# Router logits computed with the gate weights stationary, stored expert-major, and transposed to token rows before routing

A Trainium2 kernel in raw Bass, reviewed for correctness before it was run.

## The reference

~~~python
import numpy as np
import jax
import jax.numpy as jnp
def _softmax(x, axis=-1):
    return jax.nn.softmax(x, axis=axis)
def _gelu(x):
    return jax.nn.gelu(x, approximate=True)
def _silu(x):
    return jax.nn.silu(x)
def _sigmoid(x):
    return jax.nn.sigmoid(x)
def _layernorm(x, axis=-1, eps=1e-05):
    m = jnp.mean(x, axis=axis, keepdims=True)
    v = jnp.var(x, axis=axis, keepdims=True)
    return (x - m) / jnp.sqrt(v + eps)
def _scatter_add(tgt, idx, src, axis=0):
    return tgt.at[idx].add(src)
def _segment_sum(src, seg, n):
    return jax.ops.segment_sum(src, seg, n)
kernel_name = 'mk_flamingo_gated_d1_seqx_r4_f12157'
def setup_inputs(seed: int=0):
    np.random.seed(seed)
    _w = jnp.asarray
    def _rec_inputs():
        import jax
        import jax.numpy as jnp
        _rk = jax.random.key(seed)
        x = -0.0003929 + 0.9999 * jax.random.normal(jax.random.fold_in(_rk, 1), (4, 512, 512), jnp.float32)
        _lenS = 512 - jax.random.randint(jax.random.fold_in(_rk, 7), (4,), 0, max(1, 512 // 4) + 1, jnp.int32)
        _lenS2 = 64 - jax.random.randint(jax.random.fold_in(_rk, 8), (4,), 0, max(1, 64 // 4) + 1, jnp.int32)
        _ctx_2048P = jax.random.normal(jax.random.fold_in(_rk, 11), (4, 16, 512), jnp.float32)
        _ctx_2048c = jax.random.dirichlet(jax.random.fold_in(_rk, 511), 0.3 * jnp.ones((16,), jnp.float32), (4, 64))
        _ctx_2048t = jnp.einsum('bsk,bkd->bsd', _ctx_2048c, _ctx_2048P)
        _ctx_2048t = _ctx_2048t * jax.lax.rsqrt(jnp.mean(jnp.square(_ctx_2048t)) + 1e-12) * 0.953939
        ctx_2048 = -0.000514642 + 1.00011 * (_ctx_2048t + 0.3 * jax.random.normal(jax.random.fold_in(_rk, 611), (4, 64, 512), jnp.float32))
        _validS = jnp.arange(512)[None, :] < _lenS[:, None]
        _validS2 = jnp.arange(64)[None, :] < _lenS2[:, None]
        _causal = jnp.tril(jnp.ones((512, 512), dtype=bool))
        mask_BxS2_ik0 = jnp.where(jnp.broadcast_to(_validS2[:, :], (4, 64)), 0, 1).astype(jnp.int32)
        _g = jax.random.normal(jax.random.fold_in(_rk, 9001), (2, 1), jnp.float32)
        _g = jnp.sign(_g) * jnp.maximum(jnp.abs(_g), 1.0) + (_g == 0) * 1.0
        g_xattn = _g[0]
        g_ffn = _g[1]
        return (x, ctx_2048, mask_BxS2_ik0, g_xattn, g_ffn)
    x, ctx_2048, mask_BxS2_ik0, g_xattn, g_ffn = _rec_inputs()
    def _L0_xattn_setup():
        import jax, jax.numpy as jnp
        import numpy as np
        import math
        H = 512
        NH = 16
        HD = H // NH
        EPS_LN = 1e-05
        RES_SCALE_MAX = 0.3
        def _nan_clean(x, lim=10000.0):
            return jnp.nan_to_num(x, nan=0.0, posinf=lim, neginf=-lim)
        key = jax.random.key(seed)
        ks = jax.random.split(key, 12)
        B, S, T = (4, 512, 64)
        std = 1.0 / math.sqrt(H)
        return {'hidden_states': jax.random.normal(ks[0], (B, S, H), jnp.float32), 'audio_tokens': jax.random.normal(ks[1], (B, T, H), jnp.float32), 'attention_mask': jax.random.randint(ks[2], (B, T), 0, 2, jnp.int32), 'Wq': jax.random.normal(ks[3], (H, H), jnp.float32) * std, 'bq': jnp.zeros((H,), jnp.float32), 'Wk': jax.random.normal(ks[4], (H, H), jnp.float32) * std, 'bk': jnp.zeros((H,), jnp.float32), 'Wv': jax.random.normal(ks[5], (H, H), jnp.float32) * std, 'bv': jnp.zeros((H,), jnp.float32), 'Wo': jax.random.normal(ks[6], (H, H), jnp.float32) * std, 'bo': jnp.zeros((H,), jnp.float32), 'ln_gamma': jnp.ones((H,), jnp.float32), 'ln_beta': jnp.zeros((H,), jnp.float32), 'residual_scale': jnp.float32(0.05)}
    _L0_xattn_all = _L0_xattn_setup()
    _L0_xattn_in = {k: v for k, v in _L0_xattn_all.items() if k in ('Wq', 'bq', 'Wk', 'bk', 'Wv', 'bv', 'Wo', 'bo', 'ln_gamma', 'ln_beta', 'residual_scale')}
    del _L0_xattn_all
    def _L0_ffn_setup():
        import jax, jax.numpy as jnp
        import numpy as np
        B, S, H, I, E, K = (4, 512, 512, 1024, 8, 2)
        key = jax.random.key(seed)
        k1, k2, k3, k4 = jax.random.split(key, 4)
        return {'hidden_states': jax.random.normal(k1, (B, S, H), dtype=jnp.float32), 'gate_weight': jax.random.normal(k2, (E, H), dtype=jnp.float32) * 0.02, 'gate_up_proj': jax.random.normal(k3, (E, 2 * I, H), dtype=jnp.float32) * 0.02, 'down_proj': jax.random.normal(k4, (E, H, I), dtype=jnp.float32) * 0.02}
    _L0_ffn_all = _L0_ffn_setup()
    _L0_ffn_in = {k: v for k, v in _L0_ffn_all.items() if k in ('gate_weight', 'gate_up_proj', 'down_proj')}
    del _L0_ffn_all
    return {'x': x, 'ctx_2048': ctx_2048, 'mask_BxS2_ik0': mask_BxS2_ik0, 'g_xattn': g_xattn, 'g_ffn': g_ffn, 'L0_xattn_Wq': _L0_xattn_in['Wq'], 'L0_xattn_bq': _L0_xattn_in['bq'], 'L0_xattn_Wk': _L0_xattn_in['Wk'], 'L0_xattn_bk': _L0_xattn_in['bk'], 'L0_xattn_Wv': _L0_xattn_in['Wv'], 'L0_xattn_bv': _L0_xattn_in['bv'], 'L0_xattn_Wo': _L0_xattn_in['Wo'], 'L0_xattn_bo': _L0_xattn_in['bo'], 'L0_xattn_ln_gamma': _L0_xattn_in['ln_gamma'], 'L0_xattn_ln_beta': _L0_xattn_in['ln_beta'], 'L0_xattn_residual_scale': _L0_xattn_in['residual_scale'], 'L0_ffn_gate_weight': _L0_ffn_in['gate_weight'], 'L0_ffn_gate_up_proj': _L0_ffn_in['gate_up_proj'], 'L0_ffn_down_proj': _L0_ffn_in['down_proj']}
def reference(x, ctx_2048, mask_BxS2_ik0, g_xattn, g_ffn, L0_xattn_Wq, L0_xattn_bq, L0_xattn_Wk, L0_xattn_bk, L0_xattn_Wv, L0_xattn_bv, L0_xattn_Wo, L0_xattn_bo, L0_xattn_ln_gamma, L0_xattn_ln_beta, L0_xattn_residual_scale, L0_ffn_gate_weight, L0_ffn_gate_up_proj, L0_ffn_down_proj):
    import jax
    import jax.numpy as jnp
    def _L0_xattn_ref(hidden_states, audio_tokens, attention_mask, Wq, bq, Wk, bk, Wv, bv, Wo, bo, ln_gamma, ln_beta, residual_scale):
        import jax, jax.numpy as jnp
        import numpy as np
        import math
        H = 512
        NH = 16
        HD = H // NH
        EPS_LN = 1e-05
        RES_SCALE_MAX = 0.3
        def _nan_clean(x, lim=10000.0):
            return jnp.nan_to_num(x, nan=0.0, posinf=lim, neginf=-lim)
        B, S, _ = hidden_states.shape
        T = audio_tokens.shape[1]
        hs = _nan_clean(hidden_states).astype(jnp.float32)
        at = _nan_clean(audio_tokens).astype(jnp.float32)
        def proj(x, W, b, L):
            y = x @ W.T + b
            return y.reshape(B, L, NH, HD).transpose(0, 2, 1, 3)
        q = _nan_clean(proj(hs, Wq, bq, S))
        k = _nan_clean(proj(at, Wk, bk, T))
        v = _nan_clean(proj(at, Wv, bv, T))
        scale = max(math.sqrt(HD), 1e-08)
        scores = jnp.einsum('bhsd,bhtd->bhst', q, k) / scale
        scores = jnp.clip(scores, -50.0, 50.0)
        scores = jnp.nan_to_num(scores, nan=0.0, posinf=50.0, neginf=-50.0)
        attend = (attention_mask.astype(jnp.float32) > 0.5)[:, None, None, :]
        scores = jnp.where(attend, scores, -10000.0)
        scores = jnp.clip(scores, -50.0, 50.0)
        probs = jax.nn.softmax(scores, axis=-1)
        probs = jnp.nan_to_num(probs, nan=0.0, posinf=1.0, neginf=0.0)
        probs = probs / (probs.sum(axis=-1, keepdims=True) + 1e-08)
        ctx = jnp.einsum('bhst,bhtd->bhsd', probs, v)
        ctx = ctx.transpose(0, 2, 1, 3).reshape(B, S, H)
        delta = _nan_clean(ctx @ Wo.T + bo)
        rs = jnp.clip(residual_scale, 0.0, RES_SCALE_MAX)
        delta = rs * delta
        mu = delta.mean(axis=-1, keepdims=True)
        var = jnp.mean((delta - mu) ** 2, axis=-1, keepdims=True)
        delta = (delta - mu) / jnp.sqrt(var + EPS_LN) * ln_gamma + ln_beta
        return delta
    def _L0_ffn_ref(hidden_states, gate_weight, gate_up_proj, down_proj):
        import jax, jax.numpy as jnp
        import numpy as np
        B, S, H, I, E, K = (4, 512, 512, 1024, 8, 2)
        b, s, h = hidden_states.shape
        num_experts, top_k = (gate_weight.shape[0], K)
        x = hidden_states.reshape(-1, h)
        router_logits = x @ gate_weight.T
        probs = jax.nn.softmax(router_logits.astype(jnp.float32), axis=-1)
        top_v, top_i = jax.lax.top_k(probs, top_k)
        top_v = top_v / top_v.sum(axis=-1, keepdims=True)
        combine_w = jnp.einsum('tke,tk->te', jax.nn.one_hot(top_i, num_experts, dtype=top_v.dtype), top_v).astype(x.dtype)
        def expert_step(acc, inp):
            gu, dp, w = inp
            gate, up = jnp.split(x @ gu.T, 2, axis=-1)
            hidden = jax.nn.silu(gate) * up
            y = hidden @ dp.T
            return (acc + w[:, None] * y, None)
        out, _ = jax.lax.scan(expert_step, jnp.zeros_like(x), (gate_up_proj, down_proj, combine_w.T))
        return out.reshape(b, s, h)
    x = x + jnp.tanh(g_xattn[0]) * _L0_xattn_ref(_layernorm(x, axis=-1), ctx_2048, mask_BxS2_ik0, L0_xattn_Wq, L0_xattn_bq, L0_xattn_Wk, L0_xattn_bk, L0_xattn_Wv, L0_xattn_bv, L0_xattn_Wo, L0_xattn_bo, L0_xattn_ln_gamma, L0_xattn_ln_beta, L0_xattn_residual_scale)
    x = x + jnp.tanh(g_ffn[0]) * _L0_ffn_ref(_layernorm(x, axis=-1), L0_ffn_gate_weight, L0_ffn_gate_up_proj, L0_ffn_down_proj)
    return x
_drawn_inputs = setup_inputs
def setup_inputs(seed=0):
    import zlib
    import numpy as np
    out = dict(_drawn_inputs(seed))
    spreads = {'L0_xattn_bq': (0.0, 0.272),
     'L0_xattn_bk': (0.0, 0.8),
     'L0_xattn_bv': (0.0, 0.1),
     'L0_xattn_bo': (0.0, 0.1),
     'L0_xattn_ln_gamma': (1.0, 0.2),
     'L0_xattn_ln_beta': (0.0, 0.1)}
    factors = {}
    for name, (base, spread) in spreads.items():
        noise = np.random.default_rng([zlib.crc32(name.encode()), seed]).standard_normal(out[name].shape)
        drawn = base * np.exp(spread * noise) if base else spread * noise
        out[name] = jnp.asarray(drawn.astype(out[name].dtype))
    for name, factor in factors.items():
        out[name] = (out[name] * factor).astype(out[name].dtype)
    return out
~~~

## The kernel before

This version passed the check below.

Parts that the change does not touch are left out, as marked.

~~~python
import concourse.bass as bass
from concourse import mybir
from contextlib import ExitStack
ALU = mybir.AluOpType
ACT = mybir.ActivationFunctionType
AX = mybir.AxisListType
F32 = mybir.dt.float32
F32R = mybir.dt.float32r
I32 = mybir.dt.int32
F16 = mybir.dt.float16
P = 128
H = 512
KC = H // P
NB = 4
S = 512
TT = S // P
NT = NB * TT
TOK = NB * S
T = 64
CT = (NB + 1) * T
NH, HD = 16, 32
PAIRS = NH // 2
E = 8
I = 1024
TOPK = 2
GU = 4
DH = 2
PW = 4 * 512
IC = I // P
MAXT = TOK * TOPK // P + E - 1
V_ORDER = (3, 0, 1, 2)
SLOTT = MAXT + 1
EPS = 1e-5
INV_SCALE = float(HD) ** -0.5
CLIP = 50.0 / INV_SCALE
NEG_BIG = -3.0e38
HW = H + E
def flamingo_gated_block(nc, x, ctx_t, mask, w_attn, b_cols, b_rows, gates, gate_t, w_exp, out):
    st = ExitStack()
    with st:
        def sb(name, shape, dt=F32, scope=st):
            return scope.enter_context(nc.sbuf_tensor(name, shape, dt))
        def sem(name):
            return st.enter_context(nc.semaphore(name))
        bank = [st.enter_context(nc.psum_tensor(f"bank{i}", [P, 512], F32)) for i in range(8)]
        h_dram = nc.dram_tensor("h_rows", [TOK + P, HW], F32).ap()
        h_rows = h_dram.rearrange("(n p) d -> n p d", p=P)[:, :, 0:H]
        h_cw = h_dram.rearrange("(n p) d -> p n d", p=P)[:, 0:NT, H:HW]
        pad_cw = h_dram.rearrange("(n p) d -> n p d", p=P)[NT][:, H:HW]
        out_rows = out.rearrange("(n p) d -> n p d", p=P)
        x_b = x.rearrange("(b t p) d -> b p t d", p=P, t=TT)
        ident = sb("ident", [P, P])
        logits = sb("logits", [P, NT, E])
        gate_w = sb("gate_w", [P, KC, E])
        gsc = sb("gsc", [P, 3])
        tg = sb("tg", [P, 3])
        slot_idx = sb("slot_idx", [P, SLOTT], I32)
        w_cur = sb("w_cur", [P, 1])
        tile_tab = sb("tile_tab", [P, SLOTT, 4], I32)
        n_tiles = sb("n_tiles", [P, 4], I32)
        iota_e = sb("iota_e", [P, NT, E])
        iota_e2 = sb("iota_e2", [P, NT, E])
        iota_n = sb("iota_n", [P, E, 16])
        iota_tile = sb("iota_tile", [P, SLOTT], F16)
        iota_p = sb("iota_p", [P, P], F16)
        tok1 = sb("tok1", [P, NT], F16)
        pidx = sb("pidx", [P, 1])
        tri = sb("tri", [P, E, E])
        upper = sb("upper", [P, P], F16)
        ones = sb("ones", [P, P], F16)
        pa = ExitStack()
# ... lines 72 to 93 left out
        ex_lo = sb("ex_lo", [P, 2, S], F32R, pa)
        ht = sb("ht", [P, 2, KC, P], F32, pa)
        k_all = sb("k_all", [P, KC, NB * T], F32, pa)
        v_all = sb("v_all", [P, NB + 1, H], F32, pa)
# ... lines 98 to 130 left out
        pe_ = ExitStack()
        raw = sb("raw", [P, GU + DH, PW], F32, pe_)
        g_hi = sb("g_hi", [P, GU, KC, 512], F32R, pe_)
        g_lo = sb("g_lo", [P, GU, KC, 512], F32R, pe_)
        dn_hi = sb("dn_hi", [P, DH, 4, H], F32R, pe_)
        dn_lo = sb("dn_lo", [P, DH, 4, H], F32R, pe_)
        xg = sb("xg", [P, HW + 1], F32, pe_)
        gt_hi = sb("gt_hi", [P, KC, P], F32R, pe_)
        gt_lo = sb("gt_lo", [P, KC, P], F32R, pe_)
        silu = sb("silu", [P, GU, 256], F32, pe_)
        hid = sb("hid", [P, GU, 256], F32, pe_)
        hd_hi = sb("hd_hi", [P, IC, P], F32R, pe_)
        hd_lo = sb("hd_lo", [P, IC, P], F32R, pe_)
        y_sb = sb("y_sb", [P, H], F32, pe_)
        g_idx = sb("g_idx", [P, 1], I32, pe_)
        s_idx = sb("s_idx", [P, 1], I32, pe_)
        pr = ExitStack()
        NE3, NE4, OH4 = [P, NT, E], [P, TOPK, NT, E], [P, TOPK, NT, SLOTT]
        eq = sb("eq", NE3, F32, pr)
        tmp3 = sb("tmp3", NE3, F32, pr)
        lg2 = sb("lg2", NE3, F32, pr)
        oh = sb("oh", NE4, F32, pr)
        sel = sb("sel", [P, NT + 1, E], F16, pr)
        cw = sb("cw", NE3, F32, pr)
        m1 = sb("m1", [P, NT, 1], F32, pr)
        m2 = sb("m2", [P, NT, 1], F32, pr)
        i1 = sb("i1", [P, NT, 1], F32, pr)
        wk = sb("wk", [P, TOPK, NT], F32, pr)
        wden = sb("wden", [P, NT], F32, pr)
        prod = sb("prod", NE4, F32, pr)
        rank = sb("rank", [P, TOPK, NT], F32, pr)
        rank_i = sb("rank_i", [P, TOPK, NT], I32, pr)
        tile_i = sb("tile_i", [P, TOPK, NT], I32, pr)
        place_i = sb("place_i", [P, TOPK, NT], I32, pr)
        tile_f = sb("tile_f", [P, TOPK, NT], F16, pr)
        place_f = sb("place_f", [P, TOPK, NT], F16, pr)
        base_f = sb("base_f", [P, TOPK, NT], F32, pr)
# ... lines 168 to 181 left out
        def f32(ap):
            return ap.bitcast(F32)
        wload = [sem(f"attn_weights{w}_loaded") for w in range(4)]
        cload, xload, rload, crload, setup = (sem(n) for n in
# ... lines 186 to 197 left out
        pair_mm, o_ev, den_c, den_r, r_h, r_l, r_mm, o_nd, o_h, o_l = (sem(n) for n in
            ("pair_product", "context_copied", "sums_copied", "sums_inverted", "inverse_hi", "inverse_lo",
             "inverse_spread", "context_normalised", "o_hi_done", "o_lo_done"))
        d_mm, d_ready, dstats, dmean, dvar, drstd, dgam, xb_done, x1_done = (sem(n) for n in
            ("delta_product", "delta_scaled", "delta_stats", "delta_mean", "delta_var", "delta_rstd",
             "delta_gamma", "x_with_beta", "x1_done"))
        hstats, hmean, hvar, hrstd, h_done = (sem(n) for n in ("h_stats", "h_mean", "h_var", "h_rstd", "h_done"))
        h_tr, h_ev, lg_mm, lg_done = (sem(n) for n in ("h_transposed", "h_evacuated", "logits_product", "logits_done"))
        x1_store, h_store, pad_store = sem("x1_stored"), sem("h_stored"), sem("pad_rows_stored")
        rt, rt_pool, rt_act, rt_pe = (sem(n) for n in ("routing_vector", "routing_pool", "routing_act", "routing_product"))
        slots, cw_ready, cw_store, w_next = sem("slots_ready"), sem("combine_weights_ready"), sem("combine_weights_stored"), sem("slot_weights_copied")
        tables = sem("tables_ready")
# ... lines 210 to 217 left out
        def product3(eng, psum, a_hi, a_lo, b_hi, b_lo, n=KC, first=True, last=True):
            for k in range(n):
                for j, (a, b) in enumerate(((a_hi, b_hi), (a_hi, b_lo), (a_lo, b_hi))):
                    mm = eng.matmul(psum, a(k), b(k), start=(first and k == 0 and j == 0),
                                    stop=(last and k == n - 1 and j == 2))
            return mm
        weight_halves = ((wk_hi[:, :, :], wk_lo[:, :, :]), (wv_hi[:, :, :], wv_lo[:, :, :]),
                         (w_hi[:, 0, :, :], w_lo[:, 0, :, :]), (w_hi[:, 1, :, :], w_lo[:, 1, :, :]))
        def h_bank(t, tail):
            return bank[t % 2 + (4 if tail and t >= 2 else 0)]
        def v_heads(n, q, g):
            v = v_all[g * T:g * T + T, bass.ds(n + 1 - g, 1), :].rearrange("p o (m a d) -> p (o m) a d", m=KC, a=4)
            return v[:, :, 2 * q + g, :]
        def plain(eng):
            eng.wait_ge(wload[0], 16)
        @block.sync
        def _(sp):
# ... lines 235 to 270 left out
            sp.wait_ge(h_store, 16 * (NT + TT))
            sp.wait_ge(lg_done, TT + NT)
            for p in range(GU, GU + DH):
                sp.dma_start(raw[:, p, :], w_exp[0, p]).then_inc(raw_in[p], 16)
# ... lines 275 to 285 left out
        def _(pool):
            pool.memset(ident[:, :], 0.0).then_inc(setup, 1)
            pool.wait_ge(setup, 1)
            pool.affine_select(out=ident[:, :], in_=ident[:, :], compare_op=ALU.not_equal, fill=1.0,
# ... lines 290 to 383 left out
            with pool.Fori(0, used) as g:
# ... lines 385 to 387 left out
                pool.wait_ge(w_next, g + 1)
                pool.tensor_copy(g_idx[:, :], slot_idx[:, bass.ds(g + 1, 1)]).then_inc(idx_g, 1)
                plain(pool)
                pool.wait_ge(idx_g, g + 1)
                gather()
                plain(pool)
                pool.wait_ge(y_ready, g + 2)
                pool.tensor_copy(s_idx[:, :], slot_idx[:, bass.ds(g, 1)]).then_inc(idx_s, 1)
                plain(pool)
                pool.wait_ge(idx_s, g + 1)
                pool.indirect_dma_start(out=out[:, :],
                                        out_offset=bass.IndirectOffsetOnAxis(ap=s_idx[:, 0:1], axis=0),
                                        in_=y_sb[:, :], in_offset=None,
                                        compute_op=ALU.add).then_inc(scat, 16)
# ... lines 402 to 406 left out
        def _(dve):
            dve.sem_inc(hd_l, 2)
            dve.sem_inc(lg_done, TT)
            dve.wait_ge(crload, 16)
            dve.wait_ge(c_h, 1)
            dve.tensor_tensor(c_lo[:, :, :], c_raw[:, :, :], f32(c_hi[:, :, :]), ALU.subtract).then_inc(c_l, 1)
            def split_weight(w):
                hi, lo = (a.rearrange("p k n -> p (k n)") for a in weight_halves[w])
                dve.wait_ge(w_hi_done, w + 1)
                dve.tensor_tensor(lo, raw[:, w, :], f32(hi), ALU.subtract).then_inc(w_lo_done, 1)
            def ln_statistics(n, tiles=range(TT)):
                for t in tiles:
                    if t == 0:
                        dve.wait_ge(xload, (n + 1) * 16)
                    bn = dve.bn_stats(st_a[:, t, :], xs[:, t, :])
                if TT - 1 not in tiles:
                    return
                bn.then_inc(ln_stats, 1)
                plain(dve)
# ... lines 426 to 440 left out
            def k_low(n):
                for g in range(4):
                    r = slice(g * HD, g * HD + HD)
                    c = slice((g % 2) * T, (g % 2) * T + T)
                    dve.wait_ge(k_h, n * 4 + g + 1)
                    dve.tensor_tensor(kbd_lo[r, :, c], k_all[r, :, bass.ds(n * T, T)], f32(kbd_hi[r, :, c]),
                                      ALU.subtract).then_inc(k_l, 1)
            def v_low(n):
# ... lines 449 to 467 left out
            def update(n, t):
                dve.wait_ge(h_store, (n + 1) * 16 * TT)
                dve.wait_ge(d_mm, n * TT + t + 1)
                dve.scalar_tensor_tensor(out=dh[:, t, :], in0=bank[2 + t % 2][:, :], scalar=tg[:, 2:3],
                                         in1=rows[:, 1, :], op0=ALU.mult, op1=ALU.add).then_inc(d_ready, 1)
                dve.wait_ge(d_ready, n * TT + t + 1)
                dve.bn_stats(st6[:, t, :], dh[:, t, :]).then_inc(dstats, 1)
                plain(dve)
# ... lines 476 to 482 left out
                dve.wait_ge(dgam, n * TT + t + 1)
                dve.wait_ge(drstd, n * TT + t + 1)
                dve.wait_ge(xb_done, n * TT + t + 1)
                dve.scalar_tensor_tensor(out=xr[:, t, :], in0=dh[:, t, :], scalar=rs[:, t:t + 1],
                                         in1=xr[:, t, :], op0=ALU.mult, op1=ALU.add).then_inc(x1_done, 1)
                dve.wait_ge(x1_done, n * TT + t + 1)
                dve.bn_stats(st6h[:, t, :], xr[:, t, :]).then_inc(hstats, 1)
                plain(dve)
                dve.wait_ge(hstats, n * TT + t + 1)
                dve.bn_aggr(mvh[:, t, :], st6h[:, t, :]).then_inc(hmean, 1)
                dve.wait_ge(hmean, n * TT + t + 1)
                dve.tensor_scalar(veh[:, t:t + 1], mvh[:, t, 1:2], EPS, None, ALU.add).then_inc(hvar, 1)
            def normalised(n, t):
                dve.wait_ge(hrstd, n * TT + t + 1)
                dve.tensor_scalar(dh[:, t, :], xr[:, t, :], mvh[:, t, 0:1], rsh[:, t:t + 1],
                                  ALU.subtract, ALU.mult).then_inc(h_done, 1)
            def keep_logits(n, t, tail=False):
                dve.wait_ge(lg_mm, n * TT + t + 1)
                dve.tensor_copy(logits[:, bass.ds(n * TT + t, 1), :],
                                h_bank(t, tail)[:, 0:E].unsqueeze(1)).then_inc(lg_done, 1)
            def batch(b, back, front):
                for s in range(PAIRS + 1):
                    if s < PAIRS:
                        dve.wait_ge(s_mm, b * PAIRS + s + 1)
                        if s >= 2 or back:
                            dve.wait_ge(s_exp, b * PAIRS + s - 1)
                        dve.tensor_scalar(sc[:, s % 2, :], bank[4 + s % 2][:, :], lim[:, bass.ds(b, 1)], -CLIP,
                                          ALU.min, ALU.max).then_inc(s_clip, 1)
                    if s == 0:
                        if back:
                            normalise(b - 1, 0)
                            normalise(b - 1, 1)
                        q_low(b, 2)
                        if back:
                            v_low(b)
                            normalise(b - 1, 2)
                            normalise(b - 1, 3)
                        q_low(b, 3)
# ... lines 521 to 556 left out
            for h in range(2):
                dve.tensor_tensor(k_all[:, 2 * h:2 * h + 2, :], bank[6 + h][:, :].rearrange("p (k t) -> p k t", k=2),
                                  bcol[:, 1, 2 * h:2 * h + 2].unsqueeze(2).to_broadcast([P, 2, NB * T]),
                                  ALU.add).then_inc(kv_sb, 1)
            def v_bias(i, places):
# ... lines 562 to 594 left out
                if t >= 2:
                    normalised(NB - 1, t - 2)
            for t in range(TT):
                keep_logits(NB - 1, t, tail=True)
            def split_lo(dst, hi, p, done):
                dve.tensor_tensor(dst.rearrange("p k n -> p (k n)"), raw[:, p, :],
                                  f32(hi.rearrange("p k n -> p (k n)")), ALU.subtract).then_inc(done, 1)
            def first_gu(p):
                dve.wait_ge(gu_hi, p + 1)
                split_lo(g_lo[:, p, :, :], g_hi[:, p, :, :], p, gu_split)
            step = [0]
            def link(ins):
                step[0] += 1
                ins.then_inc(rt, 1)
                dve.wait_ge(rt, step[0])
            def bc(ap):
                return ap.to_broadcast(NE3)
            dve.wait_ge(rt_pool, 12)
            dve.wait_ge(lg_done, TT + NT)
            def choose(c, lg, m):
                link(dve.tensor_reduce(m[:, :, 0], lg, AX.X, ALU.max))
                link(dve.tensor_tensor(eq[:, :, :], lg, bc(m[:, :, :]), ALU.is_equal))
                link(dve.scalar_tensor_tensor(out=tmp3[:, :, :], in0=eq[:, :, :], scalar=-float(E),
                                              in1=iota_e[:, :, :], op0=ALU.mult, op1=ALU.add))
                link(dve.tensor_reduce(i1[:, :, 0], tmp3[:, :, :], AX.X, ALU.min))
                link(dve.tensor_tensor(oh[:, c, :, :], iota_e2[:, :, :], bc(i1[:, :, :]), ALU.is_equal))
            choose(0, logits[:, :, :], m1)
            link(dve.scalar_tensor_tensor(out=lg2[:, :, :], in0=oh[:, 0, :, :], scalar=NEG_BIG,
                                          in1=logits[:, :, :], op0=ALU.mult, op1=ALU.add))
            choose(1, lg2[:, :, :], m2)
            link(dve.tensor_tensor(wk[:, 1, :], m2[:, :, 0], m1[:, :, 0], ALU.subtract))
            diff_step[0] = step[0]
            dve.memset(sel[:, NT, :], 0.0)
            link(dve.tensor_tensor(sel[:, 0:NT, :], oh[:, 0, :, :], oh[:, 1, :, :], ALU.add))
            sel_step[0] = step[0]
            dve.wait_ge(rt_act, 1)
            link(dve.tensor_scalar(wden[:, :], wk[:, 1, :], 1.0, None, ALU.add))
            link(dve.reciprocal(wk[:, 0, :], wden[:, :]))
            link(dve.tensor_scalar(wk[:, 0, :], wk[:, 0, :], tg[:, 1:2], None, ALU.mult))
            link(dve.tensor_tensor(wk[:, 1, :], wk[:, 1, :], wk[:, 0, :], ALU.mult))
            link(dve.tensor_tensor(prod[:, :, :, :], oh[:, :, :, :], wk[:, :, :].unsqueeze(3).to_broadcast(NE4), ALU.mult))
            link(dve.tensor_tensor(cw[:, :, :], prod[:, 0, :, :], prod[:, 1, :, :], ALU.add))
            dve.sem_inc(cw_ready, 1)
            dve.wait_ge(rt_pe, 1)
            link(dve.tensor_tensor(prod[:, :, :, :], oh[:, :, :, :],
                                   bank[0][:, 0:NT * E].rearrange("p (t e) -> p t e", e=E).unsqueeze(1).to_broadcast(NE4),
                                   ALU.mult))
            link(dve.tensor_reduce(rank[:, :, :], prod[:, :, :, :], AX.X, ALU.add))
            link(dve.tensor_copy(rank_i[:, :, :], rank[:, :, :]))
            link(dve.tensor_scalar(place_i[:, :, :], rank_i[:, :, :], P - 1, None, ALU.bitwise_and))
            link(dve.tensor_copy(place_f[:, :, :], place_i[:, :, :]))
            link(dve.tensor_tensor(cmp_n[:, :, :], bank[0][:, NT * E:(NT + 1) * E].unsqueeze(2).to_broadcast([P, E, 16]),
                                   iota_n[:, :, :], ALU.is_gt))
            link(dve.tensor_reduce(tl[:, :, 0], cmp_n[:, :, :], AX.X, ALU.add))
            link(dve.tensor_scalar(tl[:, :, 0], tl[:, :, 0], 1.0, None, ALU.max))
            link(dve.tensor_tensor(trm[:, :, :], tri[:, :, :],
                                   tl[:, :, 0].unsqueeze(1).to_broadcast([P, E, E]), ALU.mult))
            link(dve.tensor_reduce(tend[:, :, 0], trm[:, :, :], AX.X, ALU.add))
            link(dve.tensor_tensor(base[:, :], tend[:, :, 0], tl[:, :, 0], ALU.subtract))
            link(dve.tensor_tensor(prod[:, :, :, :], oh[:, :, :, :],
                                   base[:, :].unsqueeze(1).unsqueeze(1).to_broadcast(NE4), ALU.mult))
            link(dve.tensor_reduce(base_f[:, :, :], prod[:, :, :, :], AX.X, ALU.add))
            link(dve.tensor_scalar(tile_i[:, :, :], rank_i[:, :, :], 7, None, ALU.logical_shift_right))
            link(dve.tensor_copy(tile_f[:, :, :], tile_i[:, :, :]))
            link(dve.tensor_tensor(tile_f[:, :, :], tile_f[:, :, :], base_f[:, :, :], ALU.add))
            for c in range(TOPK):
                link(dve.tensor_tensor(oh_tile[:, c, :, :], iota_tile[:, :].unsqueeze(1).to_broadcast([P, NT, SLOTT]),
                                       tile_f[:, c, :].unsqueeze(2).to_broadcast([P, NT, SLOTT]), ALU.is_equal))
                link(dve.tensor_tensor(tok_tile[:, c, :, :], oh_tile[:, c, :, :],
                                       tok1[:, :].unsqueeze(2).to_broadcast([P, NT, SLOTT]), ALU.mult))
                link(dve.tensor_tensor(oh_place[:, c, :, :], iota_p[:, :].unsqueeze(1).to_broadcast([P, NT, P]),
                                       place_f[:, c, :].unsqueeze(2).to_broadcast([P, NT, P]), ALU.is_equal))
                token_step[c] = step[0]
            dve.wait_ge(rt_pe, 2)
            link(dve.tensor_copy(tv[:, :], bank[2][:, 0:SLOTT]))
            link(dve.tensor_scalar(tz[:, :], tv[:, :], 0.0, pidx[:, 0:1], ALU.is_equal, ALU.mult))
            link(dve.scalar_tensor_tensor(out=tz[:, :], in0=tv[:, :], scalar=-1.0, in1=tz[:, :],
                                          op0=ALU.add, op1=ALU.add))
            link(dve.tensor_copy(slot_idx[:, :], tz[:, :]))
            dve.sem_inc(slots, 1)
            link(dve.tensor_tensor(ind[:, :, :], iota_tile[:, :].unsqueeze(1).to_broadcast([P, E, SLOTT]),
                                   tend[:, :, :].to_broadcast([P, E, SLOTT]), ALU.is_ge))
            link(dve.tensor_reduce(tabf[:, :, 0], ind[:, 0:E - 1, :].rearrange("p e n -> p n e"), AX.X, ALU.add))
            link(dve.memset(tabf[:, :, 1:4], 0.0))
            link(dve.tensor_tensor(tabf[:, 0:SLOTT - 1, 1], tabf[:, 1:SLOTT, 0], tabf[:, 0:SLOTT - 1, 0], ALU.subtract))
            link(dve.tensor_copy(tabf[:, 1:SLOTT, 2], tabf[:, 0:SLOTT - 1, 1]))
            link(dve.memset(tabf[:, 0:1, 2:3], 1.0))
            link(dve.tensor_copy(tile_tab[:, :, :], tabf[:, :, :]))
            link(dve.tensor_copy(n_tiles[:, 0:1], tend[:, E - 1, :]))
            dve.sem_inc(tables, 1)
            first_gu(0)
            dve.wait_ge(gt_h, 1)
# ... lines 687 to 692 left out
            with dve.Fori(0, used) as g:
                expert = dve.value_load(tile_tab[0:1, bass.ds(g, 1), 0:1].rearrange("p a b -> p (a b)"), min_val=0, max_val=E - 1)
                last = dve.value_load(tile_tab[0:1, bass.ds(g, 1), 1:2].rearrange("p a b -> p (a b)"), min_val=0, max_val=1)
                first = dve.value_load(tile_tab[0:1, bass.ds(g, 1), 2:3].rearrange("p a b -> p (a b)"), min_val=0, max_val=1)
                def hidden_lo(p):
                    dve.wait_ge(hd_h, g * GU + p + 1)
# ... lines 699 to 730 left out
        def _(act):
# ... lines 732 to 734 left out
            act.dma_start(gsc[:, :], gates.partition_broadcast(P)).then_inc(cload, 16)
            act.dma_start(gate_w[:, :, :], gate_t).then_inc(cload, 16)
            act.dma_start(rows[:, :, :], b_rows.partition_broadcast(P)).then_inc(cload, 16)
            act.wait_ge(crload, 16)
            act.activation(c_hi[:, :, :], c_raw[:, :, :], ACT.Copy).then_inc(c_h, 1)
            def split_weight(w):
                act.wait_ge(wload[w], 16)
                hi = weight_halves[w][0].rearrange("p k n -> p (k n)")
                act.activation(hi, raw[:, w, :], ACT.Copy).then_inc(w_hi_done, 1)
            def normalise_x(n, tiles=range(TT)):
                act.wait_ge(ln_bias, n + 1)
                for t in tiles:
                    act.activation(hs[:, t, :], xs[:, t, :], ACT.Identity, scale=rs_a[:, t:t + 1],
                                   bias=nm_a[:, t:t + 1]).then_inc(hs_done, 1)
# ... lines 749 to 756 left out
            def k_high(n):
                for g in range(4):
                    r = slice(g * HD, g * HD + HD)
                    act.activation(kbd_hi[r, :, (g % 2) * T:(g % 2) * T + T], k_all[r, :, bass.ds(n * T, T)],
                                   ACT.Copy).then_inc(k_h, 1)
            def v_high(n):
# ... lines 763 to 766 left out
            def o_high(n, m):
                act.wait_ge(o_nd, n * KC + m + 1)
                act.activation(o_hi[:, m, :], o_n[:, m % 2, :], ACT.Copy).then_inc(o_h, 1)
            def h_copy(n, t, tail=False):
                act.wait_ge(h_tr, n * TT + t + 1)
                if tail and t >= 2:
                    act.wait_ge(lg_mm, n * TT + t - 1)
                act.activation(ht[:, t % 2, :, :].rearrange("p k n -> p (k n)"), h_bank(t, tail)[:, :],
                               ACT.Copy).then_inc(h_ev, 1)
            def batch(b, back, front):
# ... lines 777 to 846 left out
            h_copy(NB - 1, 2, tail=True)
            h_copy(NB - 1, 3, tail=True)
            first_gu(2)
            act.wait_ge(rt, diff_step[0])
# ... lines 851 to 858 left out
            with act.Fori(0, used) as g:
                expert = act.value_load(tile_tab[0:1, bass.ds(g, 1), 0:1].rearrange("p a b -> p (a b)"), min_val=0, max_val=E - 1)
                last = act.value_load(tile_tab[0:1, bass.ds(g, 1), 1:2].rearrange("p a b -> p (a b)"), min_val=0, max_val=1)
                first = act.value_load(tile_tab[0:1, bass.ds(g, 1), 2:3].rearrange("p a b -> p (a b)"), min_val=0, max_val=1)
                def hidden_hi(p):
                    act.wait_ge(hd_tr, g * GU + p + 1)
# ... lines 865 to 895 left out
                act.wait_ge(y_ready, g + 2)
                act.activation(w_cur[:, :], xg[:, bass.ds(expert + last + H, 1)], ACT.Copy).then_inc(w_next, 1)
        @block.tensor
        def _(pe):
            pe.sem_inc(y_ready, 1)
            pe.wait_ge(setup, 12)
            def x_transposes(n, chunks=range(KC)):
                pe.wait_ge(hs_done, n * TT + TT)
                for k in chunks:
                    if k >= 2:
                        pe.wait_ge(xt_l, n * KC + k - 1)
                    for t in range(TT):
                        tr = pe.transpose(bank[k % 2][:, t * P:(t + 1) * P], hs[:, t, k * P:(k + 1) * P], ident[:, :])
                    tr.then_inc(xt_tr, 1)
            def q_product(n, m):
                if m == 0:
# ... lines 912 to 924 left out
            def pv(b, s, back):
# ... lines 926 to 938 left out
                for a, e_ in enumerate((ex_hi, ex_lo)):
                    mm = pe.matmul(bank[7][:, :], hsel[:, at:at + P], e_[:, j, :],
                                   start=(s == 0 and a == 0), stop=(s == PAIRS - 1 and a == 1))
                mm.then_inc(pair_mm, 1)
            def spread(n, m):
                if m == 0:
                    pe.wait_ge(r_l, n + 1)
                    pe.wait_ge(lg_done, n * TT + TT)
                if m >= 2:
                    pe.wait_ge(o_nd, n * KC + m - 1)
                for a, r_ in enumerate((r_hi, r_lo)):
                    mm = pe.matmul(bank[m % 2][:, :], bsel[:, m, :, :].rearrange("p a d -> p (a d)"), r_[:, :],
                                   start=(a == 0), stop=(a == 1))
                mm.then_inc(r_mm, 1)
            def o_product(n, t):
                if t >= 2:
                    pe.wait_ge(d_ready, n * TT + t - 1)
                for k in range(KC):
                    if t == 0:
                        pe.wait_ge(o_l, n * KC + k + 1)
                    mm = product3(pe, bank[2 + t % 2][:, :],
                                  lambda _: o_hi[:, k, t * P:(t + 1) * P], lambda _: o_lo[:, k, t * P:(t + 1) * P],
                                  lambda _: w_hi[:, 1, k, :], lambda _: w_lo[:, 1, k, :],
                                  n=1, first=(k == 0), last=(k == KC - 1))
                mm.then_inc(d_mm, 1)
            def h_transposes(n, t, tail=False):
                pe.wait_ge(h_done, n * TT + t + 1)
                if t >= 2 and not tail:
                    pe.wait_ge(lg_done, n * TT + TT + t - 1)
                for k in range(KC):
                    tr = pe.transpose(h_bank(t, tail)[:, k * P:(k + 1) * P], dh[:, t, k * P:(k + 1) * P], ident[:, :])
                tr.then_inc(h_tr, 1)
            def router(n, t, tail=False):
                pe.wait_ge(h_ev, n * TT + t + 1)
                for k in range(KC):
                    mm = pe.matmul(h_bank(t, tail)[:, 0:E], ht[:, t % 2, k, :], gate_w[:, k, :],
                                   start=(k == 0), stop=(k == KC - 1))
                mm.then_inc(lg_mm, 1)
            def batch(b, back, front):
                for s in range(PAIRS + 1):
                    if s < PAIRS:
                        scores(b, s)
                    if s == 0:
                        pe.wait_ge(q_l, b * KC + 1)
                        q_product(b, 2)
                        if back:
                            spread(b - 1, 0)
                            spread(b - 1, 1)
                        pe.wait_ge(q_l, b * KC + 2)
                        q_product(b, 3)
                        if back:
                            spread(b - 1, 2)
                            spread(b - 1, 3)
                    if s == 4:
# ... lines 993 to 1003 left out
                    if s in (6, 7) and front:
                        if back:
                            pe.wait_ge(d_ready, b * TT + s - 7)
                        q_product(b + 1, s - 6)
                    if s >= 6 and back:
                        router(b - 1, s - 6)
                    if s in (5, 6) and back:
                        if front:
                            pe.wait_ge(xt_l, b * KC + KC + s - 2)
                        else:
                            pe.wait_ge(lg_done, b * TT)
                    if s >= 5 and back:
                        h_transposes(b - 1, s - 5)
# ... lines 1017 to 1022 left out
            for m in range(KC):
                mm = product3(pe, bank[6 + m // 2][:, (m % 2) * NB * T:(m % 2 + 1) * NB * T],
                              lambda k: wk_hi[:, k, m * P:(m + 1) * P], lambda k: wk_lo[:, k, m * P:(m + 1) * P],
                              lambda k: c_hi[:, k, 0:NB * T], lambda k: c_lo[:, k, 0:NB * T])
            mm.then_inc(kv_mm, 1)
            pe.wait_ge(w_lo_done, 2)
            for i, n in enumerate(V_ORDER):
# ... lines 1030 to 1034 left out
            pe.wait_ge(w_lo_done, 3)
            pe.wait_ge(kv_sb, 5)
            q_product(0, 0)
            pe.wait_ge(kv_sb, 6)
            q_product(0, 1)
            pe.wait_ge(kv_sb, 2 + NB + 1)
            batch(0, False, True)
            with pe.Fori(1, NB - 1) as b:
                batch(b, True, True)
            batch(NB - 1, True, False)
            for m in range(KC):
                spread(NB - 1, m)
            for t in range(TT):
                o_product(NB - 1, t)
            for t in range(TT):
                h_transposes(NB - 1, t, tail=True)
                if t >= 1:
                    router(NB - 1, t - 1, tail=True)
            router(NB - 1, TT - 1, tail=True)
            pe.wait_ge(rt_pool, 12)
            pe.wait_ge(rt, sel_step[0])
            selv = sel[:, :, :].rearrange("p t e -> p (t e)")
            width = (NT + 1) * E
            pe.matmul(bank[0][:, 0:width], upper[:, :], selv, start=True, stop=False, skip_group_check=True)
            for s in range(1, NT + 1):
                mm = pe.matmul(bank[0][:, s * E:width], ones[:, :], selv[:, 0:width - s * E],
                               start=False, stop=(s == NT), skip_group_check=True)
            mm.then_inc(rt_pe, 1)
            for c in range(TOPK):
                pe.wait_ge(rt, token_step[c])
                for t in range(NT):
                    mm = pe.matmul(bank[2][:, 0:SLOTT], oh_place[:, c, t, :], tok_tile[:, c, t, :],
                                   start=(c == 0 and t == 0), stop=(c == TOPK - 1 and t == NT - 1))
            mm.then_inc(rt_pe, 1)
            pe.wait_ge(tables, 1)
            def slot_rows(n):
                pe.wait_ge(gath, n * 16 + 16)
                for k in range(KC):
                    tr = pe.transpose(bank[6][:, k * P:(k + 1) * P], xg[:, k * P:(k + 1) * P], ident[:, :])
                tr.then_inc(gt_tr, 1)
            slot_rows(0)
            used = pe.value_load(n_tiles[0:1, 0:1], min_val=1, max_val=MAXT)
            with pe.Fori(0, used) as g:
                expert = pe.value_load(tile_tab[0:1, bass.ds(g, 1), 0:1].rearrange("p a b -> p (a b)"), min_val=0, max_val=E - 1)
                def hidden_t(p):
                    pe.wait_ge(hid_done, g * GU + p + 1)
                    pe.wait_ge(hd_l, g * GU + p + 1)
                    for c in range(2):
                        tr = pe.transpose(bank[4 + p % 2][:, c * P:(c + 1) * P], hid[:, p, c * P:(c + 1) * P], ident[:, :])
                    tr.then_inc(hd_tr, 1)
                def down(c):
                    if c % 2 == 0:
# ... lines 1087 to 1089 left out
                    if c == 0:
                        pe.wait_ge(y_ready, g + 1)
                    mm = product3(pe, bank[7][:, :], lambda k: hd_hi[:, c, :], lambda k: hd_lo[:, c, :],
                                  lambda k: dn_hi[:, c // 4, c % 4, :], lambda k: dn_lo[:, c // 4, c % 4, :],
                                  n=1, first=(c == 0), last=(c == IC - 1))
                    if c == IC - 1:
                        mm.then_inc(y_mm, 1)
                pe.wait_ge(gt_l, g + 1)
                for p in range(GU):
# ... lines 1099 to 1113 left out
def kernel(x, ctx_2048, mask_BxS2_ik0, g_xattn, g_ffn, L0_xattn_Wq, L0_xattn_bq, L0_xattn_Wk, L0_xattn_bk,
# ... lines 1115 to 1119 left out
    def c(a):
        return np.ascontiguousarray(np.asarray(a))
    def by_rows(w):
        return np.asarray(w).T.reshape(-1, P, w.shape[0]).transpose(1, 0, 2)
    mask = np.tile(np.asarray(mask_BxS2_ik0).T, (2, 1))
    ctx_t = np.asarray(ctx_2048)[[0, 1, 2, 3, 0]].transpose(2, 0, 1).reshape(KC, P, CT).transpose(1, 0, 2)
# ... lines 1126 to 1132 left out
    w_exp = np.concatenate([gu.reshape(E, GU, P, PW), dn.reshape(E, DH, P, PW)], axis=1)
    ins = dict(x=np.asarray(x).reshape(TOK, H), ctx_t=ctx_t, mask=mask, w_attn=w_attn, b_cols=b_cols,
               b_rows=b_rows, gates=gates, gate_t=gate_t, w_exp=w_exp)
    nc = bacc.Bacc("TRN2", target_bir_lowering=False, num_devices=1)
    arrays, aps = {}, {}
    for name, a in ins.items():
        arrays[f"in_{name}"] = c(a)
        aps[name] = nc.dram_tensor(f"in_{name}", a.shape, mybir.dt.from_np(a.dtype), kind="ExternalInput").ap()
    out = nc.dram_tensor("out_rows", [TOK + P, H], F32, kind="ExternalOutput").ap()
    flamingo_gated_block(nc, out=out, **aps)
    r = run_bass_kernel_spmd(nc, [arrays], core_ids=[0])
    return r.results[0]["out_rows"][:TOK].reshape(NB, S, H)
~~~

## The change

The router product swaps its operands. `gate_w` becomes the 8-column stationary operand and the transposed hidden tile `ht` streams past it, so each tile yields an `[E, P]` block that is kept in a persistent `logits_t`. The tensor engine transposes the sixteen blocks side by side into bank 3. The vector engine then copies them into a routing-scope `logits` in the old token-major layout, so the rest of the routing stays as it was with its `rt_pe` waits moved up by one.

~~~diff
--- before.py
+++ after.py
@@ -49,9 +49,9 @@
         pad_cw = h_dram.rearrange("(n p) d -> n p d", p=P)[NT][:, H:HW]
         out_rows = out.rearrange("(n p) d -> n p d", p=P)
         x_b = x.rearrange("(b t p) d -> b p t d", p=P, t=TT)
         ident = sb("ident", [P, P])
-        logits = sb("logits", [P, NT, E])
+        logits_t = sb("logits_t", [E, TOK])
         gate_w = sb("gate_w", [P, KC, E])
         gsc = sb("gsc", [P, 3])
         tg = sb("tg", [P, 3])
         slot_idx = sb("slot_idx", [P, SLOTT], I32)
@@ -145,8 +145,9 @@
         g_idx = sb("g_idx", [P, 1], I32, pe_)
         s_idx = sb("s_idx", [P, 1], I32, pe_)
         pr = ExitStack()
         NE3, NE4, OH4 = [P, NT, E], [P, TOPK, NT, E], [P, TOPK, NT, SLOTT]
+        logits = sb("logits", NE3, F32, pr)
         eq = sb("eq", NE3, F32, pr)
         tmp3 = sb("tmp3", NE3, F32, pr)
         lg2 = sb("lg2", NE3, F32, pr)
         oh = sb("oh", NE4, F32, pr)
@@ -497,10 +498,10 @@
                 dve.tensor_scalar(dh[:, t, :], xr[:, t, :], mvh[:, t, 0:1], rsh[:, t:t + 1],
                                   ALU.subtract, ALU.mult).then_inc(h_done, 1)
             def keep_logits(n, t, tail=False):
                 dve.wait_ge(lg_mm, n * TT + t + 1)
-                dve.tensor_copy(logits[:, bass.ds(n * TT + t, 1), :],
-                                h_bank(t, tail)[:, 0:E].unsqueeze(1)).then_inc(lg_done, 1)
+                dve.tensor_copy(logits_t[:, bass.ds((n * TT + t) * P, P)],
+                                h_bank(t, tail)[0:E, 0:P]).then_inc(lg_done, 1)
             def batch(b, back, front):
                 for s in range(PAIRS + 1):
                     if s < PAIRS:
                         dve.wait_ge(s_mm, b * PAIRS + s + 1)
@@ -609,9 +610,10 @@
                 dve.wait_ge(rt, step[0])
             def bc(ap):
                 return ap.to_broadcast(NE3)
             dve.wait_ge(rt_pool, 12)
-            dve.wait_ge(lg_done, TT + NT)
+            dve.wait_ge(rt_pe, 1)
+            link(dve.tensor_copy(logits[:, :, :], bank[3][:, 0:NT * E].rearrange("p (t e) -> p t e", e=E)))
             def choose(c, lg, m):
                 link(dve.tensor_reduce(m[:, :, 0], lg, AX.X, ALU.max))
                 link(dve.tensor_tensor(eq[:, :, :], lg, bc(m[:, :, :]), ALU.is_equal))
                 link(dve.scalar_tensor_tensor(out=tmp3[:, :, :], in0=eq[:, :, :], scalar=-float(E),
@@ -634,9 +636,9 @@
             link(dve.tensor_tensor(wk[:, 1, :], wk[:, 1, :], wk[:, 0, :], ALU.mult))
             link(dve.tensor_tensor(prod[:, :, :, :], oh[:, :, :, :], wk[:, :, :].unsqueeze(3).to_broadcast(NE4), ALU.mult))
             link(dve.tensor_tensor(cw[:, :, :], prod[:, 0, :, :], prod[:, 1, :, :], ALU.add))
             dve.sem_inc(cw_ready, 1)
-            dve.wait_ge(rt_pe, 1)
+            dve.wait_ge(rt_pe, 2)
             link(dve.tensor_tensor(prod[:, :, :, :], oh[:, :, :, :],
                                    bank[0][:, 0:NT * E].rearrange("p (t e) -> p t e", e=E).unsqueeze(1).to_broadcast(NE4),
                                    ALU.mult))
             link(dve.tensor_reduce(rank[:, :, :], prod[:, :, :, :], AX.X, ALU.add))
@@ -664,9 +666,9 @@
                                        tok1[:, :].unsqueeze(2).to_broadcast([P, NT, SLOTT]), ALU.mult))
                 link(dve.tensor_tensor(oh_place[:, c, :, :], iota_p[:, :].unsqueeze(1).to_broadcast([P, NT, P]),
                                        place_f[:, c, :].unsqueeze(2).to_broadcast([P, NT, P]), ALU.is_equal))
                 token_step[c] = step[0]
-            dve.wait_ge(rt_pe, 2)
+            dve.wait_ge(rt_pe, 3)
             link(dve.tensor_copy(tv[:, :], bank[2][:, 0:SLOTT]))
             link(dve.tensor_scalar(tz[:, :], tv[:, :], 0.0, pidx[:, 0:1], ALU.is_equal, ALU.mult))
             link(dve.scalar_tensor_tensor(out=tz[:, :], in0=tv[:, :], scalar=-1.0, in1=tz[:, :],
                                           op0=ALU.add, op1=ALU.add))
@@ -967,12 +969,17 @@
                     pe.wait_ge(lg_done, n * TT + TT + t - 1)
                 for k in range(KC):
                     tr = pe.transpose(h_bank(t, tail)[:, k * P:(k + 1) * P], dh[:, t, k * P:(k + 1) * P], ident[:, :])
                 tr.then_inc(h_tr, 1)
+            def logits_by_token(tiles):
+                for t in tiles:
+                    pe.wait_ge(lg_done, TT + t + 1)
+                    tr = pe.transpose(bank[3][:, t * E:(t + 1) * E], logits_t[:, t * P:(t + 1) * P], ident[0:E, 0:E])
+                return tr
             def router(n, t, tail=False):
                 pe.wait_ge(h_ev, n * TT + t + 1)
                 for k in range(KC):
-                    mm = pe.matmul(h_bank(t, tail)[:, 0:E], ht[:, t % 2, k, :], gate_w[:, k, :],
+                    mm = pe.matmul(h_bank(t, tail)[0:E, 0:P], gate_w[:, k, :], ht[:, t % 2, k, :],
                                    start=(k == 0), stop=(k == KC - 1))
                 mm.then_inc(lg_mm, 1)
             def batch(b, back, front):
                 for s in range(PAIRS + 1):
@@ -1049,9 +1056,12 @@
             for t in range(TT):
                 h_transposes(NB - 1, t, tail=True)
                 if t >= 1:
                     router(NB - 1, t - 1, tail=True)
+            pe.wait_ge(d_ready, NT)
+            logits_by_token(range(NT - TT))
             router(NB - 1, TT - 1, tail=True)
+            logits_by_token(range(NT - TT, NT)).then_inc(rt_pe, 1)
             pe.wait_ge(rt_pool, 12)
             pe.wait_ge(rt, sel_step[0])
             selv = sel[:, :, :].rearrange("p t e -> p (t e)")
             width = (NT + 1) * E
~~~

## The check

The check is the build for the chip, then a run in the instruction-level simulator with its race detector on. The run must end, and the outputs must be finite and agree with the reference within bounds. The ways it can end:

A. it passes
B. a data race: two accesses to the same memory (SBUF, PSUM or DRAM) that nothing orders, a PSUM bank conflict among them
C. a semaphore race: a wait that different increments can meet, or an increment or clear that is not ordered with a wait and can change what the wait sees
D. deadlock or hang: instructions wait on each other for ever, whether the build finds the cycle, the simulator stops, or the run times out
E. NaN or inf turns up in an output or on the way
F. wrong values: finite, but they differ from the reference by more than the check allows
G. a read of memory that was never written or still holds another tile's data, or an access out of bounds
H. the build refuses the kernel: no space, an operand or instruction that the hardware rules do not allow, or a check of the builder such as low-precision accumulation
I. the chip stops the program with an error

## The review, before the run

**Layout.** `pe.matmul(h_bank(t, tail)[0:E, 0:P], gate_w[:, k, :], ht[:, t % 2, k, :])` contracts 128 rows and gives out[e, token], 8 by 128. `keep_logits` writes it at columns `(n * TT + t) * P`. The sixteen tiles fill 16 × 128 = 2048 = TOK columns, so no byte of `logits_t` is read unwritten. The transpose takes 8 partitions by 128 columns with `ident[0:E, 0:E]` and lands in `bank[3][:, t * E:(t + 1) * E]`. The copy's `"p (t e) -> p t e"` view restores logits[p, t, e]. Only eight rows enter the contraction, so no unwritten partition can bring in a NaN.

**Bank 3.** Its last writers are `o_product(NB - 1, 1)` and `o_product(NB - 1, 3)`, read by `update`. `update` runs 16 times with one `d_ready` increment each, so `pe.wait_ge(d_ready, NT)` covers the last read. The wait cannot hang, because `h_transposes(NB - 1, 3)` already needed `h_done` 16, which follows it. After the transposes, the only reader is the first `link` of the routing. PE then waits for `rt` at `sel_step[0]`, so later use of the bank comes after that read.

**PSUM bits.** By the Trainium skill's PSUM page, a starting write clears bits, not data. Sixteen transposes packed into one bank therefore keep their values, as the existing four-per-bank transposes do. The router's four matmuls form one closed group in `h_bank`, after `h_ev` shows that the old contents were copied out.

**lg_done.** It starts at TT = 4 and gains 16. Tile t waits for 4 + t + 1. Tiles 0–11 need at most 16, which `spread(NB - 1, 0)` has already required. Tiles 12–15 need 17–20 and come after the final `router`, so `keep_logits` can supply them. DVE's tail copies need only `lg_mm`, so there is no cycle.

**logits_t.** DVE writes it and PE reads it after the matching count. While PE reads tiles 0–11, DVE writes only columns from 1536 upward.

**rt_pe and rt.** There are three PE increments: logits, ranks, tokens. The DVE waits are 1, 2 and 3 in that order. The extra `link` shifts `diff_step`, `sel_step` and `token_step`, but these are recorded rather than fixed, and ACT and PE are traced after DVE. PE reaches increment 1 without needing `rt`, so no circular wait arises.

**Dropped DVE wait.** `rt_pe` ≥ 1 follows PE's wait for `lg_done` 20. The first write into the routing scope, which may reuse attention memory, therefore still follows all `keep_logits` copies.

**Aliasing.** The attention and expert scopes start at the same shifted base, so their relative overlap is unchanged. Only routing buffers move, by 512 bytes.

**Numerics.** The product stays plain fp32 over the same four chunks. A transpose through an identity is exact in fp32, so top-2 choices should change only on ties near rounding.

**Space, the least trusted place.** `logits_t` reserves 2048 × 4 = 8192 bytes on every partition although it uses eight. The persistent set becomes about 12.4 KB. Expert buffers take about 172.1 KB, and routing about 22.5 KB with the unseen shapes inferred from use. The sum is about 207 KB with padding, against about 208 KiB usable by the skill's SBUF page. The margin is about 6 KB.

The attention phase loses 7,680 bytes net, and its full list is not shown. Estimating the steady-state buffers gives roughly 194 KiB against about 195 KiB available. It probably fits, but this is the one suspicion no visible line closes.

Chances: A 79%, B 4%, C 1%, D 2%, E 1%, F 3%, G 1%, H 8%, I 1%.

Forecast: A.

## The result

The version passed the check.

## Which parts matter

Each of these was run through the same check:

- the change without its part at lines 613 to 613 (from `dve.wait_ge(lg_done, TT + NT)`) of the kernel before: read memory that it had not written, or went out of bounds ("RuntimeError: Attempt to read data for sbuf tensor logits (id: 97) accessed memory that's potentially conflicting with /   - xs (line 42, ")
- the change without its part at lines 638 to 668 (from `dve.wait_ge(rt_pe, 1)`) of the kernel before: failed with a data race ("PsumBankConflict: PSUM bank conflict (core 0): DVE READ(bank0) and the earlier PE WRITE(bank0) both use PSUM bank 0, partitions 0-31, and nothing orders them: the earlier instruction is PE instruction #993 and engine DVE is only synchronized with PE instructions through #976. Two engines may not access one 2048-byte PSUM bank within the same 32-partition quadrant at the same time, reads included and whether or not their bytes overlap (here partitions 0-127 on PE and 0-127 on DVE): the bank is one single-ported RAM per partition and the hardware does not ")

## Why

The change moves one hand-over. Logits used to be copied to token rows tile by tile. Now they stay expert-major, PE transposes them, and DVE copies them once. Four places carry the risk.

**Filling the new `logits`.** It now lives in the routing scope `pr`, which is laid over older buffers. Only `link(dve.tensor_copy(logits[:, :, :], bank[3][:, 0:NT * E]...))` fills it, and `dve.wait_ge(rt_pe, 1)` stands before that copy. The run with this part left out decides: the tool refused a read of `logits` as "potentially conflicting with" `xs`. So the buffer overlaps at least the attention buffer `xs` (the printed message breaks off there), and without the copy `choose` would read foreign bytes.

Writing over `xs` is safe too. ACT's `normalise_x` reads `xs` and raises `hs_done`. PE waits for that count in `x_transposes`, and PE raises `rt_pe` only afterwards.

**Renumbered `rt_pe` waits.** PE raises `rt_pe` three times: after the last logits transpose, after the rank matmuls into bank 0, and after the token matmuls into bank 2. DVE waits for 1, 2 and 3 in that order.

The run with the old numbers kept ended in a PSUM bank conflict. DVE read bank 0 while it was "only synchronized with PE instructions through #976", and the conflicting write was #993. The gap of 17 equals the rank group of 1 + 16 matmuls, if the waits between are not counted. A wait for 1 is met by the logits transposes and says nothing of the ranks. The tool stopped there, so the wait for 3 before bank 2 was not shown separately; the same count argues for it.

**Bank 3.** `update` reads banks 2 and 3 and raises `d_ready` sixteen times, which `pe.wait_ge(d_ready, NT)` covers. That wait may be redundant. `h_transposes(NB - 1, 3)` already needs `h_done` 16, and DVE passes its own `d_ready` waits before reaching that point. Not run.

The transposes write disjoint 8-column slices. The Trainium skill's PSUM page says a starting write clears written bits and not data, and that several transposes may share a bank because nothing accumulates.

**`lg_done` and the split of the transposes.** The count starts at `TT` = 4 and rises by 16. Tiles 0–11 need at most 16, already required by `spread(NB - 1, 0)`. Tiles 12–15 need 17–20, and their transposes stand after the last `router` call.

Suppose the second call stood before that `router`. In PE order the wait for `lg_done` 20 would come first and the matmuls that raise `lg_mm` to 16 second. DVE's `keep_logits(NB - 1, 3)` waits for `lg_mm` 16 before it raises `lg_done` to 20. PE would wait for DVE, and DVE for a PE instruction behind that wait. Not run.

**Values.** Both matmul operands changed places, and the output slice, `logits_t`, the transpose and the `"p (t e) -> p t e"` view follow. Each column block (n·TT + t)·P of `logits_t` is written once, and 16 × 128 fills `TOK`. The pass shows that the outputs agree with the reference within the check's bounds on these inputs.

**Not settled.** No run shows how much SBUF is left or how near the second and third logits come to a tie. Partial versions of the operand swap were not run.

## On a chip

The pass does not show that fp32 logits formed with swapped operands and passed through a PE transpose round on a chip as they do in the simulator; a near tie in the top-2 choice could then pick another expert, and nothing shown measures this. The packing of sixteen transposes into bank 3 rests on the rule given above, that transposes may share a bank because nothing accumulates; its stated example is four 128×128 transposes, not sixteen narrow ones.

## The review in hindsight

The forecast was right. The deciding step was the count of `rt_pe`: "There are three PE increments: logits, ranks, tokens. The DVE waits are 1, 2 and 3 in that order." The run with the old numbers confirms that the wait before bank 0 had to become 2; it stopped there, so the wait for 3 rests on the same count alone.

The review also said that the routing scope "may reuse attention memory", and the other run names `xs` as a buffer under `logits`.

One step is thinner than its conclusion. For that reuse the review closes only the `keep_logits` copies: "The first write into the routing scope, which may reuse attention memory, therefore still follows all `keep_logits` copies." Readers of the old bytes on other engines also count. `normalise_x` on ACT reads `xs`, and it is ordered through `hs_done`, PE's wait in `x_transposes` and then `rt_pe`. The conclusion holds, but that chain was not traced.

Space was called the least trusted place; the build accepted it.

## What to carry to other kernels

When a change adds an increment ahead of others on a counting semaphore, renumber every later wait and name the instruction that each number now stands for. The old number is met early, and here that gave a PSUM bank conflict. When a buffer moves into a scope that reuses memory, find the instruction that fills it before its first read, and trace every engine and DMA that read or wrote the old bytes.
